# A change to a kernel

A Trainium2 kernel in raw Bass. Each change is traced through the code before it is run; then its result is given, and at the end why.

## The inputs

From the reference program:

~~~python
kernel_name = 'mk_dlrm_tower_d1_rec_r8_325c94'
~~~

The reference program's inputs, by name, type and shape:

~~~text
dense_ctx: float32 [2048, 16]
ids: int32 [2048, 40]
tbl_0: float32 [12500, 64]
tbl_1: float32 [1250, 64]
tbl_2: float32 [1250, 64]
tbl_3: float32 [125000, 64]
tbl_4: float32 [1250, 64]
tbl_5: float32 [12500, 64]
tbl_6: float32 [125000, 64]
tbl_7: float32 [1000, 64]
tbl_8: float32 [1000, 64]
tbl_9: float32 [125000, 64]
tbl_10: float32 [12500, 64]
tbl_11: float32 [1250, 64]
tbl_12: float32 [12500, 64]
tbl_13: float32 [1250, 64]
tbl_14: float32 [1000, 64]
tbl_15: float32 [1250, 64]
tbl_16: float32 [1250, 64]
tbl_17: float32 [1250, 64]
tbl_18: float32 [1250, 64]
tbl_19: float32 [1250, 64]
tbl_20: float32 [1000, 64]
tbl_21: float32 [1000, 64]
tbl_22: float32 [1250, 64]
tbl_23: float32 [1000, 64]
tbl_24: float32 [1250, 64]
tbl_25: float32 [12500, 64]
tbl_26: float32 [12500, 64]
tbl_27: float32 [1250, 64]
tbl_28: float32 [1250, 64]
tbl_29: float32 [12500, 64]
tbl_30: float32 [1250, 64]
tbl_31: float32 [1000, 64]
tbl_32: float32 [1000, 64]
tbl_33: float32 [1000, 64]
tbl_34: float32 [1000, 64]
tbl_35: float32 [1250, 64]
tbl_36: float32 [1250, 64]
tbl_37: float32 [1000, 64]
tbl_38: float32 [1000, 64]
tbl_39: float32 [1250, 64]
W_top1: float32 [796, 512]
b_top1: float32 [512]
W_top2: float32 [512, 256]
b_top2: float32 [256]
W_top3: float32 [256, 1]
L0_rec_W: float32 [780, 64, 64]
~~~

## The kernel

This version passes the check below.

~~~python
import concourse.bass as bass
import concourse.mybir as mybir
import numpy as np
from contextlib import ExitStack
B, F, D, DENSE = 2048, 40, 64, 16
N1, N2 = 512, 256
P128 = 128
GROUPS = 2
GB = B // GROUPS
HALF = 512
CHUNKS = GB // HALF
TILES = GB // P128
PAIRS = F // 2
def block_list():
    out = []
    for k in reversed(range(PAIRS)):
        for i in (2 * k + 1, 2 * k):
            out += [(i, jp) for jp in range(PAIRS - 1, k, -1)]
        out.append((2 * k, k))
    return out
BLOCKS = block_list()
NB = len(BLOCKS)
QUADS = NB // 4
ZQ = 16
ZT = -(-QUADS // ZQ)
DENSE_ROW = 16
W_COLS = 2 * D
LOAD_BLOCKS = 8
FIELDS = F - 1
START = {}
for _n, (_i, _jp) in enumerate(BLOCKS):
    START.setdefault(_i, _n)
COUNT = {i: sum(1 for a, _ in BLOCKS if a == i) for i in START}
def z_place(n, half):
    q, strip = n // 4, n % 4
    return 32 * strip + 2 * (q % ZQ) + half, q // ZQ
U_SLOTS, P_SLOTS, WF_SLOTS, WQ_SLOTS = 3, 8, 2, 3
MLP_STEPS = N1 // P128 + N2 // P128 + 1
def tr_at(r):
    return (r - 1) ** 2 if r >= 2 else -6 + 2 * r
def pe_order():
    steps = []
    for g in range(GROUPS):
        for r in range(PAIRS):
            at = tr_at(r)
            steps.append((g * NB + at - 0.5, ("tr", g, r)))
        for n in range(NB):
            steps.append((g * NB + n, ("main", g, n)))
        for q in range(QUADS):
            at = g * NB + 4 * q + 5.2
            steps.append((min(at, g * NB + NB - 0.6), ("red", g, q)))
        for m in range(MLP_STEPS):
            steps.append((g * NB + NB - 0.55 + 0.001 * m, ("mlp", g, m)))
    return [s for _, s in sorted(steps, key=lambda x: x[0])]
PE_STEPS = pe_order()
U_USES = [s for s in PE_STEPS if s[0] != "red"]
U_AT = {s: k for k, s in enumerate(U_USES)}
def field_seq(g, f):
    return g * FIELDS + (FIELDS - 1 - f)
def hi_key(g, f):
    if f >= FIELDS - 2 and (g or f == FIELDS - 1):
        return g * NB - 0.57 + 0.001 * (FIELDS - 1 - f)
    return g * NB + START[f + 1] + min(0.5 * COUNT[f + 1], 3.0) + 0.1
def act_order():
    steps = []
    for g in range(GROUPS):
        for r in range(PAIRS):
            at = tr_at(r)
            steps.append((g * NB + at - 0.4, ("v", g, r)))
        for f in range(FIELDS):
            steps.append((hi_key(g, f), ("hi", g, f)))
        for q in range(QUADS):
            first = g == 0 and q < WQ_SLOTS
            steps.append((-20 + q if first else g * NB + 4 * q - 8, ("wh", g, q)))
        for t in range(ZT):
            q = min(ZQ * (t + 1), QUADS) - 1
            steps.append((min(g * NB + 4 * q + 5.5, g * NB + NB - 0.58), ("z", g, t)))
        for m in range(MLP_STEPS):
            steps.append((g * NB + NB - 0.55 + 0.001 * m, ("mlp", g, m)))
    return [s for _, s in sorted(steps, key=lambda x: x[0])]
def dve_order():
    steps = []
    for g in range(GROUPS):
        for n in range(NB):
            steps.append((g * NB + n, ("mul", g, n)))
        for f in range(FIELDS):
            steps.append((max(hi_key(g, f) + 0.05, g * NB - 0.01) - 0.00001 * f, ("lo", g, f)))
    return [s for _, s in sorted(steps, key=lambda x: x[0])]
def sp_order():
    steps = []
    for g in range(GROUPS):
        for r in range(PAIRS):
            before = tr_at(r - 1) if r else -8
            steps.append((g * NB + max(before + 0.3, tr_at(r) - 8), ("nat", g, r)))
        for f in range(FIELDS):
            if f >= FIELDS - 2:
                at = g * NB + tr_at(PAIRS - 1 - f // 2) + 0.7 - 0.001 * f
            else:
                at = max(hi_key(g, f + 2) + 0.07, g * NB + 0.001, g * NB + tr_at(PAIRS - 1 - f // 2) - 0.3)
            steps.append((at - 0.00001 * f, ("dup", g, f)))
        for c in range(NB // LOAD_BLOCKS):
            at = g * NB + LOAD_BLOCKS * c - 19
            steps.append((min(at, -18) if g == 0 and c < 2 else at, ("w", g, c)))
    return [s for _, s in sorted(steps, key=lambda x: x[0])]
AHEAD, PACE = 2.5, 3.9
def pool_order():
    total = GROUPS * PAIRS * TILES * 2
    steps, done = [("wl", w) for w in range(WQ_SLOTS)], 0
    for w in range(WQ_SLOTS, GROUPS * QUADS):
        g, q = divmod(w, QUADS)
        pairs = min((4 * q + 3) ** 0.5 + AHEAD, PAIRS)
        need = min(total, max(int((g * PAIRS + pairs) * TILES * 2) + 4, int(PACE * w)))
        steps += [("gather", x) for x in range(done, need)]
        done = max(done, need)
        steps.append(("wl", w))
    return steps
STAGE_TILES = 4
UNIT = STAGE_TILES * 2
def build(nc, ids, tables, dense_t, w_blocks, w1, b1, w2, b2, w3, y):
    fp32, fp32r, i32 = mybir.dt.float32, mybir.dt.float32r, mybir.dt.int32
    ALU = mybir.AluOpType
    ACT = mybir.ActivationFunctionType
    emb = nc.dram_tensor("emb_scratch", [GROUPS, PAIRS, GB, P128], fp32, kind="Internal").ap()
    ctx = ExitStack()
    with ctx:
        def sb(name, shape, dt=fp32):
            return ctx.enter_context(nc.sbuf_tensor(name, shape, dt))
        def sem(name):
            return ctx.enter_context(nc.semaphore(name))
        V = sb("V", [P128, PAIRS, GB])
        dup = sb("dup", [P128, 2, GB])
        hl = sb("hl", [P128, 2, GB], fp32r)
        wf = sb("wf", [P128, WF_SLOTS, LOAD_BLOCKS * W_COLS])
        wh = sb("wh", [P128, WQ_SLOTS, 4 * W_COLS], fp32r)
        wl = sb("wl", [P128, WQ_SLOTS, 4 * W_COLS], fp32r)
        P = sb("P", [P128, P_SLOTS, GB])
        z = sb("z", [P128, ZT, GB])
        w1s = sb("w1s", [P128, ZT, N1])
        w2s = sb("w2s", [P128, N1 // P128, N2])
        w3s = sb("w3s", [P128, N2 // P128])
        b1s = sb("b1s", [P128, N1 // P128])
        b2s = sb("b2s", [P128, N2 // P128])
        stage = sb("stage", [P128, 2, STAGE_TILES, P128])
        nat = sb("nat", [P128, TILES, P128])
        idx = sb("idx", [P128, GROUPS * TILES, F], i32)
        ident = sb("ident", [P128, P128])
        sel = sb("sel", [P128, 62])
        Ups = ctx.enter_context(nc.psum_tensor("Ups", [P128, U_SLOTS, GB], fp32))
        Zps = ctx.enter_context(nc.psum_tensor("Zps", [P128, GB], fp32))
        consts_loaded = sem("consts_loaded")
        idx_loaded = sem("idx_loaded")
        ident_zeroed = sem("ident_zeroed")
        ident_ready = sem("ident_ready")
        sel_zeroed = sem("sel_zeroed")
        sel_ready = sem("sel_ready")
        gathered = [sem("gathered0"), sem("gathered1")]
        emb_written = [sem("emb_written0"), sem("emb_written1")]
        nat_loaded = sem("nat_loaded")
        dup_loaded = [sem("dup_loaded0"), sem("dup_loaded1")]
        wf_loaded = [sem("wf_loaded0"), sem("wf_loaded1")]
        dense_loaded = sem("dense_loaded")
        tr_done = sem("tr_done")
        main_done = sem("main_done")
        red_done = sem("red_done")
        mlp_done = sem("mlp_done")
        mul_done = sem("mul_done")
        lo_done = sem("lo_done")
        v_done = sem("v_done")
        hi_done = sem("hi_done")
        wh_done = sem("wh_done")
        z_done = sem("z_done")
        mlp_out = sem("mlp_out")
        wl_done = sem("wl_done")
        y_written = sem("y_written")
        block = ctx.enter_context(nc.Block())
        def wait(eng, s, value):
            if value > 0:
                eng.wait_ge(s, value)
        @block.sync
        def _(sp):
            sp.dma_start(idx[:, :, :], ids.rearrange("(t p) f -> p t f", p=P128)).then_inc(idx_loaded, 16)
            for dst, src in (
                (w1s[:, :, :], w1), (w2s[:, :, :], w2.rearrange("(k p) n -> p k n", p=P128)),
                (w3s[:, :], w3),
                (b1s[:, :], b1),
                (b2s[:, :], b2),
            ):
                sp.dma_start(dst, src).then_inc(consts_loaded, 16)
            for kind, g, x in sp_order():
                if kind == "w":
                    c = g * (NB // LOAD_BLOCKS) + x
                    wait(sp, wl_done, 2 * (c - 1))
                    wait(sp, wh_done, 2 * (c - 1))
                    for h in range(2):
                        sp.dma_start(wf[D * h:D * h + D, c % WF_SLOTS, :],
                                     w_blocks[:, x * LOAD_BLOCKS * W_COLS:(x + 1) * LOAD_BLOCKS * W_COLS]
                                     ).then_inc(wf_loaded[c % WF_SLOTS], 16)
                elif kind == "nat":
                    m = g * PAIRS + x
                    wait(sp, tr_done, m)
                    wait(sp, emb_written[0], 16 * (m + 1))
                    wait(sp, emb_written[1], 16 * (m + 1))
                    sp.dma_start(nat[:, :, :], emb[g, x].rearrange("(t p) c -> p t c", p=P128)
                                 ).then_inc(nat_loaded, 16)
                else:
                    s = field_seq(g, x)
                    wait(sp, lo_done, s - 1)
                    wait(sp, v_done, g * PAIRS + PAIRS - x // 2)
                    for h in range(2):
                        sp.dma_start(dup[D * h:D * h + D, s % 2, :],
                                     V[D * (x % 2):D * (x % 2) + D, x // 2, :]).then_inc(dup_loaded[s % 2], 16)
            sp.wait_ge(y_written, 16 * GROUPS)
        @block.gpsimd
        def _(pool):
            pool.memset(ident[:, :], 0.0).then_inc(ident_zeroed, 1)
            pool.wait_ge(ident_zeroed, 1)
            pool.affine_select(out=ident[:, :], in_=ident[:, :], compare_op=ALU.not_equal, fill=1.0, base=0,
                               pattern=[[-1, P128]], channel_multiplier=1).then_inc(ident_ready, 1)
            pool.wait_ge(idx_loaded, 16)
            n_units = GROUPS * PAIRS * 2
            def write_out(u):
                g, rest = divmod(u, PAIRS * 2)
                r, h = divmod(rest, 2)
                pool.wait_ge(gathered[u % 2], 16 * UNIT * (u // 2 + 1))
                rows = slice(h * STAGE_TILES * P128, (h + 1) * STAGE_TILES * P128)
                pool.dma_start(emb[g, r, rows, :].rearrange("(t p) c -> p t c", p=P128), stage[:, u % 2, :, :]
                               ).then_inc(emb_written[u % 2], 16)
            for kind, x in pool_order():
                if kind == "gather":
                    u, k = divmod(x, UNIT)
                    g, rest = divmod(u, PAIRS * 2)
                    r, h = divmod(rest, 2)
                    t, f = k // 2, k % 2
                    if k == 0 and u >= 2:
                        pool.wait_ge(emb_written[u % 2], 16 * (u // 2))
                    field = 2 * (PAIRS - 1 - r) + f
                    tile = g * TILES + h * STAGE_TILES + t
                    pool.indirect_dma_start(
                        out=stage[:, u % 2, t, D * f:D * f + D], out_offset=None, in_=tables[field][:, :],
                        in_offset=bass.IndirectOffsetOnAxis(ap=idx[:, tile, field:field + 1], axis=0),
                    ).then_inc(gathered[u % 2], 16)
                    if k == 3 and u >= 1:
                        write_out(u - 1)
                    if u == n_units - 1 and k == UNIT - 1:
                        write_out(u)
                else:
                    c = x // 2
                    pool.wait_ge(wf_loaded[c % WF_SLOTS], 32 * (c // WF_SLOTS + 1))
                    pool.wait_ge(wh_done, x + 1)
                    wait(pool, main_done, 4 * (x - WQ_SLOTS + 1))
                    half = slice((x % 2) * 4 * W_COLS, (x % 2 + 1) * 4 * W_COLS)
                    pool.tensor_tensor(wl[:, x % WQ_SLOTS, :], wf[:, c % WF_SLOTS, half], wh[:, x % WQ_SLOTS, :],
                                       ALU.subtract).then_inc(wl_done, 1)
        @block.scalar
        def _(act):
            act.wait_ge(consts_loaded, 16 * 5)
            for kind, g, x in act_order():
                if kind == "v":
                    slot = U_AT[("tr", g, x)] % U_SLOTS
                    act.wait_ge(tr_done, g * PAIRS + x + 1)
                    if g:
                        act.wait_ge(mul_done, (g - 1) * NB + NB - PAIRS + x + 1)
                    act.copy(V[:, PAIRS - 1 - x, :], Ups[:, slot, :]).then_inc(v_done, 1)
                elif kind == "hi":
                    s = field_seq(g, x)
                    act.wait_ge(dup_loaded[s % 2], 32 * (s // 2 + 1))
                    if s >= 2:
                        g2, f2 = divmod(s - 2, FIELDS)
                        f2 = FIELDS - 1 - f2
                        act.wait_ge(main_done, g2 * NB + START[f2] + COUNT[f2])
                    act.copy(hl[:, s % 2, :], dup[:, s % 2, :]).then_inc(hi_done, 1)
                elif kind == "wh":
                    w = g * QUADS + x
                    c = w // 2
                    act.wait_ge(wf_loaded[c % WF_SLOTS], 32 * (c // WF_SLOTS + 1))
                    wait(act, main_done, 4 * (w - WQ_SLOTS + 1))
                    wait(act, wl_done, w - WQ_SLOTS + 1)
                    half = slice((w % 2) * 4 * W_COLS, (w % 2 + 1) * 4 * W_COLS)
                    act.copy(wh[:, w % WQ_SLOTS, :], wf[:, c % WF_SLOTS, half]).then_inc(wh_done, 1)
                elif kind == "z":
                    act.wait_ge(red_done, g * QUADS + min(ZQ * (x + 1), QUADS))
                    act.copy(z[:, x, :], Zps[:, :]).then_inc(z_done, 1)
                    if x == ZT - 1:
                        act.wait_ge(z_done, (g + 1) * ZT)
                        act.dma_start(z[DENSE_ROW:DENSE_ROW + DENSE, x, :],
                                      dense_t[:, g * GB:(g + 1) * GB]).then_inc(dense_loaded, 16)
                else:
                    slot = U_AT[("mlp", g, x)] % U_SLOTS
                    act.wait_ge(mlp_done, g * MLP_STEPS + x + 1)
                    if x < 4:
                        act.activation(P[:, x, :], Ups[:, slot, :], ACT.Relu, bias=b1s[:, x:x + 1]
                                       ).then_inc(mlp_out, 1)
                    elif x < 6:
                        act.activation(P[:, x, :], Ups[:, slot, :], ACT.Relu, bias=b2s[:, x - 4:x - 3]
                                       ).then_inc(mlp_out, 1)
                    else:
                        act.copy(P[0:1, 6, :], Ups[0:1, slot, :]).then_inc(mlp_out, 1)
                        act.wait_ge(mlp_out, (g + 1) * MLP_STEPS)
                        act.dma_start(y[g * GB:(g + 1) * GB, :].rearrange("n o -> o n"), P[0:1, 6, :]
                                      ).then_inc(y_written, 16)
        @block.vector
        def _(dve):
            dve.memset(sel[:, :], 0.0).then_inc(sel_zeroed, 1)
            dve.wait_ge(sel_zeroed, 1)
            dve.memset(sel[0:D, 30:31], 1.0).then_inc(sel_ready, 1)
            dve.memset(sel[D:P128, 31:32], 1.0).then_inc(sel_ready, 1)
            for kind, g, x in dve_order():
                if kind == "mul":
                    n = g * NB + x
                    slot = U_AT[("main", g, x)] % U_SLOTS
                    dve.wait_ge(main_done, n + 1)
                    dve.wait_ge(v_done, g * PAIRS + PAIRS - BLOCKS[x][1])
                    wait(dve, red_done, (n - P_SLOTS) // 4 + 1)
                    if g and x < P_SLOTS:
                        dve.wait_ge(y_written, 16 * g)
                        dve.wait_ge(mlp_done, MLP_STEPS * g)
                    dve.tensor_tensor(P[:, n % P_SLOTS, :], Ups[:, slot, :], V[:, BLOCKS[x][1], :], ALU.mult
                                      ).then_inc(mul_done, 1)
                else:
                    s = field_seq(g, x)
                    dve.wait_ge(hi_done, s + 1)
                    dve.tensor_tensor(hl[D:P128, s % 2, :], dup[D:P128, s % 2, :], hl[D:P128, s % 2, :], ALU.subtract
                                      ).then_inc(lo_done, 1)
        @block.tensor
        def _(pe):
            pe.wait_ge(ident_ready, 1)
            pe.wait_ge(sel_ready, 2)
            pe.wait_ge(consts_loaded, 16 * 5)
            def wait_slot(step):
                k = U_AT[step] - U_SLOTS
                if k < 0:
                    return
                kind, g, x = U_USES[k]
                if kind == "main":
                    pe.wait_ge(mul_done, g * NB + x + 1)
                elif kind == "tr":
                    pe.wait_ge(v_done, g * PAIRS + x + 1)
                else:
                    pe.wait_ge(mlp_out, g * MLP_STEPS + x + 1)
            for step in PE_STEPS:
                kind, g, x = step
                if kind != "red":
                    wait_slot(step)
                    slot = U_AT[step] % U_SLOTS
                if kind == "tr":
                    m = g * PAIRS + x
                    pe.wait_ge(nat_loaded, 16 * (m + 1))
                    for t in range(TILES):
                        last = pe.transpose(Ups[:, slot, P128 * t:P128 * (t + 1)], nat[:, t, :], ident[:, :])
                    last.then_inc(tr_done, 1)
                elif kind == "main":
                    i = BLOCKS[x][0]
                    w, s = g * QUADS + x // 4, field_seq(g, i)
                    pe.wait_ge(wh_done, w + 1)
                    pe.wait_ge(wl_done, w + 1)
                    pe.wait_ge(lo_done, s + 1)
                    cols = slice((x % 4) * W_COLS, (x % 4 + 1) * W_COLS)
                    for c in range(CHUNKS):
                        out = Ups[:, slot, HALF * c:HALF * (c + 1)]
                        v = hl[:, s % 2, HALF * c:HALF * (c + 1)]
                        pe.matmul(out, wh[:, w % WQ_SLOTS, cols], v, start=True, stop=False)
                        last = pe.matmul(out, wl[:, w % WQ_SLOTS, cols], v, start=False, stop=True)
                    last.then_inc(main_done, 1)
                elif kind == "red":
                    q = x % ZQ
                    pe.wait_ge(mul_done, g * NB + 4 * x + 4)
                    if q == 0:
                        wait(pe, z_done, g * ZT + x // ZQ)
                    for c in range(CHUNKS):
                        for strip in range(4):
                            n = g * NB + 4 * x + strip
                            last = pe.matmul(Zps[32 * strip:32 * strip + 32, HALF * c:HALF * (c + 1)],
                                             sel[:, 30 - 2 * q:62 - 2 * q],
                                             P[:, n % P_SLOTS, HALF * c:HALF * (c + 1)],
                                             start=q == 0, stop=q == ZQ - 1 or x == QUADS - 1)
                    last.then_inc(red_done, 1)
                elif x < 4:
                    for c in range(CHUNKS):
                        for k in range(ZT):
                            if x == 0 and c == 0 and k >= ZT - 2:
                                pe.wait_ge(z_done, g * ZT + k + 1)
                            if x == 0 and c == 0 and k == ZT - 1:
                                pe.wait_ge(dense_loaded, 16 * (g + 1))
                            last = pe.matmul(Ups[:, slot, HALF * c:HALF * (c + 1)],
                                             w1s[:, k, P128 * x:P128 * (x + 1)], z[:, k, HALF * c:HALF * (c + 1)],
                                             start=k == 0, stop=k == ZT - 1)
                    last.then_inc(mlp_done, 1)
                elif x < 6:
                    m = x - 4
                    for c in range(CHUNKS):
                        for k in range(4):
                            if x == 4 and c == 0:
                                pe.wait_ge(mlp_out, g * MLP_STEPS + k + 1)
                            last = pe.matmul(Ups[:, slot, HALF * c:HALF * (c + 1)],
                                             w2s[:, k, P128 * m:P128 * (m + 1)], P[:, k, HALF * c:HALF * (c + 1)],
                                             start=k == 0, stop=k == 3)
                    last.then_inc(mlp_done, 1)
                else:
                    for c in range(CHUNKS):
                        for k in range(2):
                            if c == 0:
                                pe.wait_ge(mlp_out, g * MLP_STEPS + 5 + k)
                            last = pe.matmul(Ups[0:1, slot, HALF * c:HALF * (c + 1)], w3s[:, k:k + 1],
                                             P[:, 4 + k, HALF * c:HALF * (c + 1)], start=k == 0, stop=k == 1)
                    last.then_inc(mlp_done, 1)
def kernel(**inputs):
    import concourse.bacc as bacc
    from concourse.bass_utils import run_bass_kernel_spmd
    W = np.asarray(inputs["L0_rec_W"])
    first = {}
    for i in range(F):
        first[i] = sum(F - 1 - a for a in range(i))
    wb = np.zeros((D, NB, 2, D), W.dtype)
    for n, (i, jp) in enumerate(BLOCKS):
        for half in range(2):
            j = 2 * jp + half
            if j > i:
                wb[:, n, half, :] = W[first[i] + j - i - 1]
    W1 = np.asarray(inputs["W_top1"])
    w1 = np.zeros((P128, ZT, N1), W1.dtype)
    for n, (i, jp) in enumerate(BLOCKS):
        for half in range(2):
            j = 2 * jp + half
            if j > i:
                row, tile = z_place(n, half)
                w1[row, tile] = W1[first[i] + j - i - 1]
    pairs = F * (F - 1) // 2
    w1[DENSE_ROW:DENSE_ROW + DENSE, ZT - 1] = W1[pairs:]
    arrays = {
        "ids": np.ascontiguousarray(inputs["ids"]),
        "dense_t": np.ascontiguousarray(np.asarray(inputs["dense_ctx"]).T),
        "w_blocks": wb.reshape(D, NB * W_COLS),
        "w1": w1,
        "b1": np.ascontiguousarray(np.asarray(inputs["b_top1"]).reshape(-1, P128).T),
        "w2": np.ascontiguousarray(inputs["W_top2"]),
        "b2": np.ascontiguousarray(np.asarray(inputs["b_top2"]).reshape(-1, P128).T),
        "w3": np.ascontiguousarray(np.asarray(inputs["W_top3"]).reshape(-1, P128).T),
    }
    for f in range(F):
        arrays[f"tbl_{f}"] = np.ascontiguousarray(inputs[f"tbl_{f}"])
    nc = bacc.Bacc("TRN2", target_bir_lowering=False, num_devices=1)
    t = {k: nc.dram_tensor(k, a.shape, mybir.dt.from_np(a.dtype), kind="ExternalInput").ap()
         for k, a in arrays.items()}
    y = nc.dram_tensor("y", [B, 1], mybir.dt.float32, kind="ExternalOutput").ap()
    build(nc, t["ids"], [t[f"tbl_{f}"] for f in range(F)], t["dense_t"], t["w_blocks"], t["w1"], t["b1"],
          t["w2"], t["b2"], t["w3"], y)
    r = run_bass_kernel_spmd(nc, [arrays], core_ids=[0])
    return r.results[0]["y"]
~~~

## The check

Each version is built for the chip and then run in the instruction-level simulator with its race detector on. The run must end, and the outputs must be finite and agree with the reference within bounds. A version can fail by a data race, a semaphore race, a deadlock, NaN or inf, wrong values, a read of memory that it has not written, or a refusal by the build. The simulator fills memory that was never written with NaN and refuses most reads of bytes that still belong to an earlier tile. The race detector takes semaphore waits and drains, with what follows from them, as order. Queue order serves between TensorE's matmuls and transposes, except in the row-tile case below; on another engine it does not order a compute instruction's write after an earlier compute instruction's read, whatever the distance. It also counts as data races, when nothing orders them, two engines on one PSUM bank and 32-partition quadrant, reads included; two matmuls from different row tiles of one tiling mode into one bank and quadrant; and two Pool instructions in which different Q7 cores both read or both write the same 16 partitions, the cores being counted from each operand's start partition. A wait on an engine's compute instruction covers its earlier compute instructions. Most reads of SBUF or PSUM bytes last written under another tensor's name are refused, padding included.

## Change 1, to the kernel above

~~~diff
--- before.py
+++ after.py
@@ -37,7 +37,7 @@
 U_SLOTS, P_SLOTS, WF_SLOTS, WQ_SLOTS = 3, 8, 2, 3
 MLP_STEPS = N1 // P128 + N2 // P128 + 1
 def tr_at(r):
-    return (r - 1) ** 2 if r >= 2 else -6 + 2 * r
+    return max((r - 1) ** 2, r * r - 7) if r >= 2 else -6 + 2 * r
 def pe_order():
     steps = []
     for g in range(GROUPS):
@@ -102,13 +102,14 @@
             at = g * NB + LOAD_BLOCKS * c - 19
             steps.append((min(at, -18) if g == 0 and c < 2 else at, ("w", g, c)))
     return [s for _, s in sorted(steps, key=lambda x: x[0])]
-AHEAD, PACE = 2.5, 3.9
+AHEAD, PACE = 2.0, 3.9
 def pool_order():
     total = GROUPS * PAIRS * TILES * 2
-    steps, done = [("wl", w) for w in range(WQ_SLOTS)], 0
+    done = UNIT
+    steps = [("gather", x) for x in range(UNIT)] + [("wl", w) for w in range(WQ_SLOTS)]
     for w in range(WQ_SLOTS, GROUPS * QUADS):
         g, q = divmod(w, QUADS)
-        pairs = min((4 * q + 3) ** 0.5 + AHEAD, PAIRS)
+        pairs = min((4 * q + 9) ** 0.5 + AHEAD, PAIRS)
         need = min(total, max(int((g * PAIRS + pairs) * TILES * 2) + 4, int(PACE * w)))
         steps += [("gather", x) for x in range(done, need)]
         done = max(done, need)
@@ -179,14 +180,15 @@
         @block.sync
         def _(sp):
             sp.dma_start(idx[:, :, :], ids.rearrange("(t p) f -> p t f", p=P128)).then_inc(idx_loaded, 16)
-            for dst, src in (
-                (w1s[:, :, :], w1), (w2s[:, :, :], w2.rearrange("(k p) n -> p k n", p=P128)),
-                (w3s[:, :], w3),
-                (b1s[:, :], b1),
-                (b2s[:, :], b2),
-            ):
-                sp.dma_start(dst, src).then_inc(consts_loaded, 16)
             for kind, g, x in sp_order():
+                if (kind, g, x) == ("w", 0, 5):
+                    for dst, src in (
+                        (w1s[:, :, :], w1), (w2s[:, :, :], w2.rearrange("(k p) n -> p k n", p=P128)),
+                        (w3s[:, :], w3),
+                        (b1s[:, :], b1),
+                        (b2s[:, :], b2),
+                    ):
+                        sp.dma_start(dst, src).then_inc(consts_loaded, 16)
                 if kind == "w":
                     c = g * (NB // LOAD_BLOCKS) + x
                     wait(sp, wl_done, 2 * (c - 1))
@@ -253,7 +255,6 @@
                                        ALU.subtract).then_inc(wl_done, 1)
         @block.scalar
         def _(act):
-            act.wait_ge(consts_loaded, 16 * 5)
             for kind, g, x in act_order():
                 if kind == "v":
                     slot = U_AT[("tr", g, x)] % U_SLOTS
@@ -286,6 +287,8 @@
                                       dense_t[:, g * GB:(g + 1) * GB]).then_inc(dense_loaded, 16)
                 else:
                     slot = U_AT[("mlp", g, x)] % U_SLOTS
+                    if g == 0 and x == 0:
+                        act.wait_ge(consts_loaded, 16 * 5)
                     act.wait_ge(mlp_done, g * MLP_STEPS + x + 1)
                     if x < 4:
                         act.activation(P[:, x, :], Ups[:, slot, :], ACT.Relu, bias=b1s[:, x:x + 1]
@@ -325,7 +328,6 @@
         def _(pe):
             pe.wait_ge(ident_ready, 1)
             pe.wait_ge(sel_ready, 2)
-            pe.wait_ge(consts_loaded, 16 * 5)
             def wait_slot(step):
                 k = U_AT[step] - U_SLOTS
                 if k < 0:
@@ -375,6 +377,8 @@
                                              start=q == 0, stop=q == ZQ - 1 or x == QUADS - 1)
                     last.then_inc(red_done, 1)
                 elif x < 4:
+                    if g == 0 and x == 0:
+                        pe.wait_ge(consts_loaded, 16 * 5)
                     for c in range(CHUNKS):
                         for k in range(ZT):
                             if x == 0 and c == 0 and k >= ZT - 2:
~~~

### Trace

1. The hunks in order.
 - `tr_at` becomes `max((r - 1) ** 2, r * r - 7)` for r >= 2. It feeds `pe_order`, `act_order` ("v") and `sp_order` ("nat", "dup"), and through `U_AT` the Ups slots.
 - `AHEAD` goes from 2.5 to 2.0, eight gathers move in front of the first three "wl", and `4 * q + 3` becomes `4 * q + 9`. This is Pool order, touching `stage`, `gathered`, `emb_written`.
 - The five constant loads move from the head of SP to just before ("w", 0, 5): w1s, w2s, w3s, b1s, b2s, `consts_loaded`.
 - ACT loses its head wait on `consts_loaded` and gains one at ("mlp", 0, 0).
 - PE does the same.

2. `tr_at` by number. The terms are equal at r = 4 (9 and 9). At r = 5 they are 16 and 18; at r = 10, 81 and 93; at r = 11, 100 and 114; at r = 19, 324 and 354. Each transpose from r = 5 on is issued later in block positions. With k = 19 - r, group k's blocks start at n = r*r, because the earlier groups hold 1 + 3 + ... + (2r - 1) blocks. On PE, the transpose key r*r - 7.5 still precedes main r*r, the first to use a field of that pair. PE's own order stays sound here.

3. Slots. `U_AT` is recomputed from `PE_STEPS`, and all users take `U_AT[...] % U_SLOTS`. `wait_slot` looks up the use three earlier and waits for that use's `mul_done`, `v_done` or `mlp_out`. A moved transpose thus still waits for its slot's consumer. Ups takes 2 banks per slot, 6 in all, and Zps takes 2, so distinct slots share no bank. The reordering makes no PSUM conflict.

4. Pool order. The first eight gathers fill stage slot 0. `k == 3 and u >= 1` is false for u = 0, so nothing is written out; unit 0 is written at k = 3 of unit 1. At w = 3, pairs = 21 ** 0.5 + 2.0 = 6.58, so need = 105 + 4 = 109. The "wl" then waits for `main_done` 4, whose PE steps need transposes 0..2. Pair 2 needs units 4 and 5 written, which takes 100 gathers, so 109 suffices. A middle trip, q = 28: pairs = 11 + 2 = 13, need 212; the wait is `main_done` 104, for which r = 10 (key 92.5) is due and r = 11 (key 113.5) is not. Eleven pairs take 180 gathers. Pool stays ahead. At g = 1 the cap of 20 pairs yields `total`, so the last unit is written. The reuse wait `emb_written[u % 2]` at k == 0 is unchanged, and ident is not touched by gathers.

5. Constants. ("w", 0, 5) has key 40 - 19 = 21 and occurs once, so five DMAs still bring `consts_loaded` to 80. Only mlp steps read w1s, w2s, w3s on PE and b1s, b2s on ACT. The first such step on each engine is ("mlp", 0, 0), and it carries `wait_ge(consts_loaded, 16 * 5)` before its reads. All 80 are required, so partial counts cannot satisfy it. "red" reads only sel and P; "v", "hi" and "wh" use none of the constants. Nobody else touches those tensors, so the move closes.

6. The ACT queue is the remaining reader of `tr_at`. Does each "hi" still come after the "v" on which its dup depends? The chain for field f is:
 - ACT: `act.wait_ge(dup_loaded[s % 2], 32 * (s // 2 + 1))`.
 - SP, before that dup: `wait(sp, v_done, g * PAIRS + PAIRS - x // 2)`.
 - ACT: `act.copy(V[:, PAIRS - 1 - x, :], ...).then_inc(v_done, 1)`.
 So hi(f) must stand behind v(19 - f // 2) in ACT's stream. "hi" keys come from `hi_key`, which the diff leaves as it was, while "v" keys moved.

7. Keys for the odd field f = 2k + 1 of pair r. `START[f + 1]` is the second field of the previous group: (r-1)^2 + (r-1) = r*r - r, and `COUNT[f + 1]` = r. For r >= 6, hi = r*r - r + 3.1. The v key was r*r - 2r + 0.6, always smaller. It is now r*r - 7.4.
 - r = 6: hi 33.1, v 28.6: in order.
 - r = 10: f = 19, hi 93.1, v 92.6: still in order, by 0.5.
 - r = 11: f = 17, hi 113.1, v 113.6: reversed.

8. Direct check of r = 11. k = 8, f = 17. Group k = 9 starts at n = 100; i = 19 has jp 19..10, ten blocks; so START[18] = 110 and COUNT[18] = 10 + 1 = 11. `hi_key(0, 17)` = 110 + min(5.5, 3) + 0.1 = 113.1; the branch `f >= FIELDS - 2` concerns only f = 37 and 38. tr_at(11) = 114, so v(0, 11) is at 113.6. ACT sorts hi(17) first.

9. Values at the stall. `field_seq(0, 17)` = 21, so ACT waits for `dup_loaded[1]` >= 32 * 11 = 352. The fields with odd s up to 19 supply ten pairs of DMAs, 320. The eleventh pair is dup(17) itself, reading V[:, 8, :], and SP first waits for `v_done` >= 20 - 8 = 12. ACT has made copies r = 0..10, so `v_done` is 11. Could another path supply the twelfth? `v_done` is incremented only in ACT's "v" branch, and v(0, 11) sits behind the blocked hi. Could a later odd dup supply 352? It follows dup(17) in SP's stream, and SP is blocked. ACT waits for SP and SP for ACT. Transposing earlier on PE cannot help, as the copy is ACT's.

10. Is anything met earlier? Up to this point the waits guarding buffer reuse are intact: `tr_done` for nat, `lo_done` s - 1 for dup, `main_done` for hl, `v_done` before each V read. The constant loads are finished well apart from these. No race or unwritten read appears before block 121, which needs field 17. Even-field hi keys sit later than their pair's odd one, so the odd case at r = 11 is first.

11. Ranking: the circular wait follows from static queue order, not timing, so it holds on every schedule, in group 0. Pool order, slots and the deferred constants closed. The forecast is a deadlock, with ACT at hi(0, 17), SP at dup(0, 17), and the other engines starved behind them.

Verdict before the run: it deadlocks (chance of passing: 2 in 100).

### Result

The version deadlocked.

~~~text
DeadlockException: Deadlock detected!
simulate(): machine quiescent with 6 timeline(s) still parked — deadlock:
  Core 0: ACT waits for SP, SP waits for ACT.
  Core 0: ACT is stuck at I-4093 (EventSemaphore, just before kernel.py:272): dup_loaded1 (Sem112) is 320 and must be >= 352. SP I-253 (DMACopy, kernel.py:212) would add 16, but SP is stuck at it; 57 more instructions would add to it.
  Core 0: SP is stuck at I-253 (DMACopy, kernel.py:212): v_done (Sem122) is 11 and must be >= 12. ACT I-4096 (TensorCopy, kernel.py:264) would add 1, but comes 2 instructions after I-4093, where ACT is stuck; 28 more instructions would add to it.
  Core 0: PL is stuck at I-1795 (EventSemaphore, just before kernel.py:254): wh_done (Sem124) is 31 and must be >= 32. ACT I-4100 (TensorCopy, kernel.py:280) would add 1, but comes 4 instructions after I-4093, where ACT is stuck; 168 more instructions would add to it.
  Core 0: PE is stuck at I-9754 (EventSemaphore, just before kernel.py:363): v_done (Sem122) is 11 and must be >= 12. ACT I-4096 (TensorCopy, kernel.py:264) would add 1, but comes 2 instructions after I-4093, where ACT is stuck; 28 more instructions would add to it.
  Core 0: DVE is stuck at I-5577 (TensorTensor, kernel.py:325): hi_done (Sem123) is 21 and must be >= 22. ACT I-4094 (TensorCopy, kernel.py:272) would add 1, but comes 1 instruction after I-4093, where ACT is stuck; 56 more instructions would add to it.
~~~

## Trying a fix

Steps 7 to 9 found it: ACT waits at hi(0, 17) for `dup_loaded1` 352 with 320, SP for `v_done` 12 with 11. Only `hi_key` lacks a `tr_at` bound, so the bound belongs there; it covers r = 11 to 19 in both groups, and the later transposes stay.

~~~diff
--- before.py
+++ after.py
@@ -61,5 +61,5 @@
     if f >= FIELDS - 2 and (g or f == FIELDS - 1):
         return g * NB - 0.57 + 0.001 * (FIELDS - 1 - f)
-    return g * NB + START[f + 1] + min(0.5 * COUNT[f + 1], 3.0) + 0.1
+    return g * NB + max(START[f + 1] + min(0.5 * COUNT[f + 1], 3.0) + 0.1, tr_at(PAIRS - 1 - f // 2) - 0.3)
 def act_order():
     steps = []
~~~

For r = 11, hi(17) moves to 113.7, behind v at 113.6 and before main 121; its lo follows at 113.75. At every later r the odd hi lies 0.1 behind v and 7.3 before its first main block, and field order holds. The waits guarding `dup` and `hl` are unchanged. The risk is a cycle in the untested second half or group 1, but mul r*r - 8 still precedes the lo, so the transpose gets its slot. Chance of passing: 91 in 100.

The patched version passed the check.

The run confirms that the `hi_key` bound cures the fault; the patched version was not run on a chip. It keeps the whole change and gives up lead: hi and lo of odd fields from r = 11 come later, at r = 19 by 8.6 block positions. "Only `hi_key` lacks a `tr_at` bound" is false: the "wh", "w" and "mul" keys have none either. "hi" is the step that waits, through its dup on SP, for a "v" copy in its own stream. The Pool hunks and the deferred loads were not tested alone.

## Why change 1 failed

The deciding rule is a cycle of waits through in-order streams; it comes from the code and the message. Before the change, from r = 6 on, the "v" key r*r - 2r + 0.6 lay r + 2.5 before the odd hi key, so the gap grew with r. A chip would hang too, since the same waits are unsatisfiable there; the Trainium skill's page "Debugging Trainium Hangs" names such a set as a cause (chip not run).

The trace in hindsight. Steps 7 to 9 decided it, and their keys and counts recount correctly. Step 4 is false where it says of pair 2 "which takes 100 gathers": unit 5 is written out at k = 3 of unit 6, so 6 * 8 + 4 = 52 gathers suffice, and 109 still covers it. Step 6 calls the ACT queue "the remaining reader of `tr_at`", but `sp_order` reads it too, for "nat" and "dup", as step 1 says, and the trace gives no SP key for either. The patched version keeps the new `tr_at`, the Pool order and the deferred constant loads, so its pass supports the closures of steps 2 to 5.

To carry over. When a key formula moves one kind of step in statically sorted engine streams, compare its key with every step on the same engine that waits for it, or that it waits for, through other engines and their queue order, for all indices: here the order first reversed only at r = 11.
